# A change to a kernel

A Trainium2 kernel in raw Bass. Each change is traced through the code before it is run; then its result is given, and at the end why.

## The inputs

From the reference program:

~~~python
kernel_name = 'mk_vit_tower_cls_d4_tok_img1024_r4_e944b1'
~~~

The reference program's inputs, by name, type and shape:

~~~text
x: float32 [8, 256, 256, 1]
cls_tok: float32 [1, 1, 256]
L0_tok_Wa: float32 [1024, 1]
L0_tok_ba: float32 [1]
L0_tok_Wd1: float32 [3072, 3]
L0_tok_bd1: float32 [3]
L0_tok_Wd2: float32 [12288, 3]
L0_tok_bd2: float32 [3]
L0_tok_Wd3: float32 [49152, 3]
L0_tok_bd3: float32 [3]
L0_attn_Wk: float32 [64, 256]
L0_attn_Wv: float32 [64, 256]
L0_attn_Wq: float32 [64, 256]
L0_attn_Wg: float32 [1, 256]
L0_attn_bg: float32 [1]
L0_attn_Wo: float32 [256, 64]
L0_ffn_norm_scale: float32 [256]
L0_ffn_w_router: float32 [8, 256]
L0_ffn_w_up: float32 [8, 1024, 256]
L0_ffn_w_down: float32 [8, 256, 512]
L1_attn_Wq_down: float32 [256, 1024]
L1_attn_Wk_down: float32 [256, 1024]
L1_attn_Wv_down: float32 [256, 1024]
L1_attn_Wq_up_c: float32 [64, 8]
L1_attn_Wq_up_e: float32 [64, 8]
L1_attn_Wk_up_c: float32 [64, 8]
L1_attn_Wk_up_e: float32 [64, 8]
L1_attn_Wv_up: float32 [64, 16]
L1_attn_Wc: float32 [256, 256]
L1_ffn_w_router: float32 [16, 256]
L1_ffn_gate_up_proj: float32 [16, 256, 1024]
L1_ffn_down_proj: float32 [16, 512, 256]
L1_ffn_w_gate: float32 [512, 256]
L1_ffn_w_up: float32 [512, 256]
L1_ffn_w_down: float32 [256, 512]
L2_attn_Win_f: float32 [1024, 256]
L2_attn_convw_f: float32 [512, 4]
L2_attn_convb_f: float32 [512]
L2_attn_Wx_f: float32 [80, 512]
L2_attn_Wdt_f: float32 [512, 16]
L2_attn_bdt_f: float32 [512]
L2_attn_Alog_f: float32 [512, 32]
L2_attn_Dp_f: float32 [512]
L2_attn_Wout_f: float32 [256, 512]
L2_attn_ln_g_f: float32 [256]
L2_attn_ln_b_f: float32 [256]
L2_attn_Win_b: float32 [1024, 256]
L2_attn_convw_b: float32 [512, 4]
L2_attn_convb_b: float32 [512]
L2_attn_Wx_b: float32 [80, 512]
L2_attn_Wdt_b: float32 [512, 16]
L2_attn_bdt_b: float32 [512]
L2_attn_Alog_b: float32 [512, 32]
L2_attn_Dp_b: float32 [512]
L2_attn_Wout_b: float32 [256, 512]
L2_attn_ln_g_b: float32 [256]
L2_attn_ln_b_b: float32 [256]
L2_attn_Wfuse: float32 [256, 512]
L2_attn_bfuse: float32 [256]
L2_ffn_gate_w: float32 [8, 256]
L2_ffn_down_w: float32 [8, 64, 256]
L2_ffn_down_b: float32 [8, 64]
L2_ffn_up_w: float32 [8, 256, 64]
L2_ffn_up_b: float32 [8, 256]
L3_attn_W_Q: float32 [256, 256]
L3_attn_W_K: float32 [256, 256]
L3_attn_W_V: float32 [256, 256]
L3_attn_W_K_prime: float32 [256, 256]
L3_attn_W_O: float32 [256, 256]
L3_attn_alpha: float32 []
L3_ffn_router_w: float32 [32, 256]
L3_ffn_router_b: float32 [32]
L3_ffn_weights1: float32 [32, 256, 64]
L3_ffn_bias1: float32 [32, 64]
L3_ffn_weights2: float32 [32, 64, 256]
L3_ffn_bias2: float32 [32, 256]
~~~

## The kernel

This version passes the check below. Parts that the changes do not touch are left out, as marked.

~~~python
from contextlib import ExitStack
import numpy as np
import concourse.bass as bass
from concourse import mybir
F32 = mybir.dt.float32
BF16 = mybir.dt.bfloat16
U32 = mybir.dt.uint32
ALU = mybir.AluOpType
ACT = mybir.ActivationFunctionType
AX = mybir.AxisListType.X
P = 128
B = 8
# ... lines 13 to 15 left out
T = IMG + 1
TP = 3 * P
BANK = 512
NEG = -1.0e30
# ... lines 20 to 26 left out
class Link:
    def __init__(self, eng, sem):
        self.eng, self.sem, self.i, self.per, self.k, self.done = eng, sem, None, 0, 0, 0
# ... lines 30 to 35 left out
        self.done, self.k, self.i, self.per = self.done + self.k, 0, i, per
    def leave(self, rounds):
        assert self.k == self.per, (self.k, self.per)
        self.done, self.k, self.i = self.done + rounds * self.per, 0, None
# ... lines 40 to 55 left out
def section_constants(nc, k, cls_tok):
    with nc.Block() as block:
# ... lines 58 to 70 left out
        def _(pool):
            pool.wait_ge(k.const_set, 1)
            nc.gpsimd.affine_select(out=k.ident[:], in_=k.ident[:], compare_op=ALU.not_equal, fill=1.0,
                                    base=0, pattern=[[-1, P]], channel_multiplier=1).then_inc(k.const_set, 1)
            pool.wait_ge(k.const_set, 2)
def section_tokens(nc, k, img, wa, wd, tok_b):
# ... lines 77 to 81 left out
    with ExitStack() as ctx:
        sb = lambda name, shape: ctx.enter_context(nc.sbuf_tensor("tok_" + name, shape, F32))
# ... lines 84 to 95 left out
        ex = sb("ex", [P, 20])
# ... lines 97 to 102 left out
        sigs = img_in, w_in, dots, summed, logits, exped, rec_done, out_done, tok_in = tuple(
            signal(nc, k.sems, "tok_" + n) for n in ("img_in", "w_in", "dots", "summed", "logits", "exped", "rec_done", "out_done", "tok_in"))
        with nc.Block() as block:
            @block.sync
            def _(sp):
                sp.dma_start(pix[:], img).then_inc(img_in, 16)
                for g in range(4):
                    for l in (1, 2, 3):
                        sp.dma_start(w[l][G * g:G * g + G], wd[l]).then_inc(w_in, 16)
                    sp.dma_start(wca[G * g:G * g + G], wa).then_inc(w_in, 16)
                sp.dma_start(bias[:], tok_b.partition_broadcast(P)).then_inc(w_in, 16)
# ... lines 114 to 125 left out
            def _(act):
                act.wait_ge(logits, 1)
                nc.scalar.activation(ex[:], lg[:], ACT.Exp).then_inc(exped, 1)
            @block.vector
            def _(dve):
# ... lines 131 to 156 left out
                dve.wait_ge(w_in, 16 * 17)
# ... lines 158 to 216 left out
def layer_norm(nc, k, block, first=0):
    sq, rstd, ps = [k.ln_sq, k.ln_cen], k.ln_rstd, k.ln_ps
    def tensor(pe, use=None):
# ... lines 220 to 242 left out
    def scalar(act):
# ... lines 244 to 249 left out
        def root(i):
# ... lines 251 to 255 left out
            nc.scalar.activation(rstd[:], rstd[:], ACT.Exp, scale=-0.5).then_inc(k.ln_std, 1)
# ... lines 257 to 261 left out
    def vector(dve, use=None):
# ... lines 263 to 278 left out
def section_memory(nc, k, wqv, wk, wg, bg, wo):
# ... lines 280 to 284 left out
    with ExitStack() as ctx:
        sb = lambda name, shape: ctx.enter_context(nc.sbuf_tensor("mem_" + name, shape, F32))
# ... lines 287 to 303 left out
        with nc.Block() as block:
            @block.sync
            def _(sp):
                for dst, src in ((w_g[:], wg), (nbg[:], bg.partition_broadcast(P)), (w_qv[:], wqv), (w_k[:], wk), (w_o[:], wo)):
                    sp.dma_start(dst, src).then_inc(s["w_in"], 16)
                clear_stale(sp, k)
            @block.gpsimd
            def _(pool):
                for i in range(B):
                    pool.wait_ge(s["decays"], i + 1)
                    for t in range(2):
                        part = dec[:, i % 2, t * T:t * T + P]
                        ins = nc.gpsimd.affine_select(out=part, in_=part, compare_op=ALU.is_ge, fill=0.0, base=0,
                                                      pattern=[[1, P]], channel_multiplier=-1)
                    ins.then_inc(s["masked"], 1)
            @block.tensor
            def _(pe):
# ... lines 321 to 377 left out
                pe.wait_ge(s["w_in"], 16 * 5)
# ... lines 379 to 391 left out
            def _(act):
# ... lines 393 to 404 left out
                def decay(i):
                    act.wait_ge(s["cols"], i + 1)
                    nc.scalar.activation(dec[:, i % 2, :], dec[:, i % 2, :], ACT.Exp).then_inc(s["decays"], 1)
# ... lines 408 to 415 left out
                nc.scalar.activation(gate[:], p_z[0:B, 0:T], ACT.Exp, bias=nbg[0:B, :], scale=-1.0).then_inc(s["exp_gate"], 1)
# ... lines 417 to 428 left out
            def _(dve):
# ... lines 430 to 434 left out
                def weigh(i):
                    dve.wait_ge(s["scored"], i + 1)
                    dve.wait_ge(s["masked"], i + 1)
# ... lines 438 to 447 left out
                dve.wait_ge(s["w_in"], 16 * 5)
# ... lines 449 to 469 left out
U = B * G
NB, NE = 6, 4
# ... lines 472 to 516 left out
def section_lat(nc, k, con, fold, w_o, rope, normed):
    scale = 1.0 / DH ** 0.5
    SW = 3 * P
    open_section(nc, k, "lat")
    with ExitStack() as ctx:
        sb = lambda name, shape, dt=F32: ctx.enter_context(nc.sbuf_tensor("lat_" + name, shape, dt))
        ps = lambda name, shape: ctx.enter_context(nc.psum_tensor("lat_" + name, shape, F32))
        wq, wk = sb("wq", [P, C, 2 * P]), sb("wk", [P, C, 2 * P])
        wv, wo = sb("wv", [P, C, D]), sb("wo", [P, 2, D])
        fd, fu = sb("fd", [P, 3, HEADS // 2, D]), sb("fu", [P, 3 * 2 * DH])
        q, kk = sb("q", [P, NB, T]), sb("k", [P, NB, T])
        qt, kt = sb("qt", [P, 2, T]), sb("kt", [P, 2, T])
        va, vr = sb("va", [P, 2, 4 * 272]), sb("vr", [HEADS, 2, D])
# ... lines 530 to 540 stand in the diff
        plq, pn = sb("plq", [HEADS, T]), sb("pn", [HEADS, T])
# ... lines 542 to 548 stand in the diff
        order = lat_slots()
        n_in = 4
        vas = va.rearrange("p i (x w) -> p i x w", w=272)
        eye16 = k.ident[0:HEADS, 0:HEADS]
        partner = [n ^ 1 if n % DH >= 8 else n for n in range(32)]
        def group(u):
            return 2 * (u % 2) + u % G // 2
        def done(eng, *key):
            eng.wait_ge(s["done"], order[key][0] + 1)
        def read_out(eng, *key):
            eng.wait_ge(free[order[key][1]], order[key][2] + 1)
        def bank(*key):
            slot = order[key][1]
            return pairs[:, slot] if slot < 2 else small[:, slot - 2]
        def released(ins, *key):
            ins.then_inc(free[order[key][1]], 1)
        with nc.Block() as block:
            @block.sync
            def _(sp):
                ld = lambda dst, src: sp.dma_start(dst, src).then_inc(s["w_in"], 16)
                sp.dma_start(fu[:], fold[3]).then_inc(s["fq_in"], 16)
                for j, sem in enumerate((s["fq_in"], s["fk_in"], s["fv_in"])):
# ... lines 571 to 577 left out
            def _(pool):
                link = Link(pool, k.pool_link)
                def last_token(i):
                    pool.wait_ge(k.ln_free, i + 2)
                    if i >= 2:
                        read_out(pool, "vl", i - 2)
                    nc.gpsimd.tensor_copy(xl[:, i % 2], k.x[:, :, i, T - 1:T].broadcast_to([P, C, HEADS])).then_inc(s["xl_in"], 1)
                def turn(pair, tile, name):
                    read_out(pool, name, pair)
                    link(nc.gpsimd.tensor_tensor(tile[:, 1, :], tile[:, 1, :], rp[:, 1, :], ALU.mult))
                    nc.gpsimd.tensor_tensor(tile[:, 0, :], tile[:, 0, :], tile[:, 1, :], ALU.add).then_inc(s[name + "_sum"], 1)
                def last_columns(u):
                    i, g = u // G, u % G
                    if i >= 2:
                        read_out(pool, "lq", i - 2)
                    pool.wait_ge(s["q_in"], u // 2 + 1)
                    hs = slice(J4 * group(u), J4 * group(u) + J4)
                    nc.gpsimd.tensor_tensor(qb[:, i % 2, g, hs], bm[:], q[:, u % NB, T - 1:T].broadcast_to([P, J4]), ALU.mult).then_inc(s["qb_in"], 1)
                for tile in (mp, qb):
                    nc.gpsimd.memset(tile[:], 0.0)
                nc.gpsimd.memset(va[:], 1.0)
# ... lines 599 to 612 stand in the diff
                def take(*key):
                    n, slot, before = order[key]
                    assert n == taken[0], (key, n, taken[0])
                    taken[0] += 1
                    if before:
                        pe.wait_ge(free[slot], before)
                    return bank(*key)
                def given(ins):
                    ins.then_inc(s["done"], 1)
                ln_tensor(pe)
                for m in range(3):
                    pe.wait_ge(s[("fq_in", "fk_in", "fv_in")[m]], 32 if m == 0 else 16)
# ... lines 625 to 629 left out
                pe.wait_ge(s["w_in"], 16 * n_in)
# ... lines 631 to 634 left out
                pe.wait_ge(s["masked"], 1)
                pe.wait_ge(s["built"], 1)
# ... lines 637 to 648 left out
                def project_last_value(i):
                    dst = take("vl", i)
                    pe.wait_ge(s["xl_in"], i + 1)
# ... lines 652 to 654 left out
                def on_diagonal(scores_):
                    return scores_[:, 0:SW].rearrange("p (t k) -> p t k", k=P)[:, 0:3:2, :]
                def scores(u, jp):
                    row, col = 0 <= u + 2 < U, 0 <= u < U
                    if row:
                        pe.wait_ge(s["q_in"], (u + 2) // 2 + 1)
                        pe.wait_ge(s["k_in"], (u + 2) // 2 + 1)
                        dst1 = take("s1", u + 2, jp)
                    if col:
                        read_out(pe, "m", u)
                        dst2 = take("s2", u, 1 - jp)
                    b1, b2 = (u + 2) % NB, u % NB
                    for t in range(2):
                        for o in range(2):
                            if row:
                                r = slice(32 * (2 * jp + o), 32 * (2 * jp + o) + 32)
                                w = (t + 1) * P
                                ins1 = nc.tensor.matmul(dst1[:, o, t * P:t * P + w], q[r, b1, t * P:t * P + P], kk[r, b1, 0:w], start=(t == 0), stop=False)
                        for o in range(2):
# ... lines 674 to 685 stand in the diff
                        given(ins2)
                def maxima(u):
                    dst = take("m", u)
                    pe.wait_ge(s["mp_in"], u + 1)
                    for t in range(2):
                        ins = nc.tensor.transpose(dst[:, t * P:t * P + P], mp[:, u % 2, t].rearrange("p j w -> p (j w)"), k.ident[:])
                    given(ins)
                def values(u):
                    i = u // G
# ... lines 695 to 702 stand in the diff
                            for o in range(2):
                                j = 2 * jp + o
                                at = t * 544 + (J4 * group(u) + j) * 32
                                q0 = t * P
                                ins = nc.tensor.matmul(po[32 * j:32 * j + 32, u % 2, q0:256], va[:, i % 2, at:at + 32], ex[:, e, o, t * 256:t * 256 + 256 - q0], start=(t == 0), stop=(t == 1))
                    ins.then_inc(s["av_done"], 1)
                def last_query(i):
                    dst = take("lq", i)
                    pe.wait_ge(s["qb_in"], (i + 1) * G)
                    for g in range(G):
                        ins = nc.tensor.matmul(dst[0:HEADS, 0:T], qb[:, i % 2, g, :], kk[:, (i * G + g) % NB, :], start=(g == 0), stop=(g == G - 1))
                    given(ins)
                def last_turn(i):
                    dst = take("lt", i)
                    pe.wait_ge(s["pn_in"], i + 1)
# ... lines 718 to 734 left out
                def outward(i, c):
                    dst = take("w", i, c)
                    read_out(pe, "le", i)
                    pe.wait_ge(s["og_in"], (i + 1) * G)
# ... lines 739 to 770 left out
            def _(act):
                ln_scalar(act)
                act.wait_ge(s["masked"], 1)
                def take_query(pair):
                    act.wait_ge(s["q_sum"], pair + 1)
                    for r in range(2):
                        ins = nc.scalar.activation(q[:, (2 * pair + r) % NB, :], qt[:, 0, :], ACT.Copy, scale=ind[:, r, 0:1])
                    ins.then_inc(s["q_in"], 1)
                def take_key(pair):
                    act.wait_ge(s["k_sum"], pair + 1)
                    for r in range(2):
                        ins = nc.scalar.activation(kk[:, (2 * pair + r) % NB, :], kt[:, 0, :], ACT.Identity, bias=ind[:, r, 1:2], scale=ind[:, r, 0:1])
                    ins.then_inc(s["k_in"], 1)
                def take_value(i):
                    done(act, "v", i)
                    if i >= 2:
                        read_out(act, "lo", i - 2)
                    released(nc.scalar.copy(vas[:, i % 2, :, 0:256].rearrange("p x (h w) -> p x h w", w=32)[:, :, :, 0:DH], bank("v", i)[:].rearrange("p (x h d) -> p x h d", x=4, d=DH)), "v", i)
                def take_last_value(i):
                    done(act, "vl", i)
                    if i >= 2:
                        read_out(act, "lo", i - 2)
                    released(nc.scalar.copy(vr[:, i % 2, :], bank("vl", i)[0:HEADS, 0:D]), "vl", i)
                def weigh(u, jp):
# ... lines 795 to 801 stand in the diff
                        act.wait_ge(s["og_in"], u - 2)
                    nc.scalar.copy(os_[:, u % 3, :], po[:, u % 2, 0:256]).then_inc(s["os_in"], 1)
                def invert(u):
                    act.wait_ge(s["spread_in"], u + 1)
                    r = rc[:, u % 2, :]
                    nc.scalar.activation(r, r, ACT.Ln).then_inc(s["log_in"], 1)
                    act.wait_ge(s["log_in"], u + 1)
                    nc.scalar.activation(r, r, ACT.Exp, scale=-1.0).then_inc(s["inv_in"], 1)
                def weigh_last_query(i):
                    done(act, "lq", i)
                    act.wait_ge(s["nlq_in"], i + 1)
                    released(nc.scalar.activation(plq[:], bank("lq", i)[0:HEADS, 0:T], ACT.Exp, bias=nlq[:, i % 2:i % 2 + 1], scale=scale), "lq", i)
# ... lines 814 to 833 left out
            def _(dve):
# ... lines 835 to 842 left out
                dve.wait_ge(s["built"], 1)
                for m in range(3):
                    for c in range(C):
                        done(dve, "fold", m, c)
                        src = bank("fold", m, c)
                        if m == 2:
                            ins = nc.vector.tensor_copy(wv[:, c, :], src[:, 0:D])
                        else:
                            for r in range(2):
# ... lines 852 to 859 stand in the diff
                        dve.wait_ge(s[name + "_in"], pair)
                    src = bank(name, pair)[:, 0:T]
                    nc.vector.tensor_tensor(tile[:, 0, :], src, rp[:, 0, :], ALU.mult)
                    released(nc.vector.stream_shuffle(tile[:, 1, :], src, partner), name, pair)
                def row_maxima(u, jp):
                    done(dve, "s1", u, jp)
                    src = bank("s1", u, jp)
                    js, at = slice(2 * jp, 2 * jp + 2), DH - DH * (u % 2)
# ... lines 868 to 870 left out
                    released(nc.vector.tensor_reduce(mp[:, u % 2, 1, js, at], src[:, :, P:3 * P], AX, ALU.max), "s1", u, jp)
                    if jp:
                        read_out(dve, "s1", u, jp)
                        dve.sem_inc(s["mp_in"], 1)
                def lower_query(u):
                    done(dve, "m", u)
                    released(nc.vector.tensor_tensor(q[:, u % NB, 0:256], q[:, u % NB, 0:256], bank("m", u)[:, 0:256], ALU.subtract), "m", u)
                def spread_sums(u):
                    dve.wait_ge(s["os_in"], u + 1)
                    if u >= 2:
                        dve.wait_ge(s["og_in"], u - 1)
                    nc.vector.stream_shuffle(rc[:, u % 2, :], os_[:, u % 3, :], [DH - DH * (u % 2)] * 32).then_inc(s["spread_in"], 1)
                def scale_values(u):
                    i, w, r = u // G, u % G // 2, u % 2
                    dve.wait_ge(s["inv_in"], u + 1)
# ... lines 886 to 890 left out
                    ins.then_inc(s["og_in"], 1)
                def last_query_max(i):
                    done(dve, "lq", i)
                    link(nc.vector.tensor_reduce(mlq[:], bank("lq", i)[0:HEADS, 0:T], AX, ALU.max))
                    nc.vector.tensor_scalar(nlq[:, i % 2:i % 2 + 1], mlq[:], -scale, None, ALU.mult).then_inc(s["nlq_in"], 1)
                def last_query_norm(i):
# ... lines 897 to 899 left out
                    nc.vector.tensor_scalar(pn[:], plq[:], slq[:, 0:1], None, ALU.mult).then_inc(s["pn_in"], 1)
# ... lines 901 to 917 left out
                for u in range(-4, U + 5):
                    i, g = u // G, u % G
                    row = 0 <= u + 2 < U
# ... lines 921 to 997 left out
def section_duo(nc, k, con, w_q, w_k, w_k2, w_v, w_o, alpha):
    A, LR = 2, 64
    scale = 1.0 / DH ** 0.5
    open_section(nc, k, "duo")
    with ExitStack() as ctx:
        sb = lambda name, shape, dt=F32: ctx.enter_context(nc.sbuf_tensor("duo_" + name, shape, dt))
# ... lines 1004 to 1006 left out
        q, kk = sb("q", [P, NB, T]), sb("k", [P, NB, A, T])
# ... lines 1008 to 1013 left out
        ex = sb("ex", [P, NE, 2, 512])
# ... lines 1015 to 1035 left out
        def done(eng, *key):
            eng.wait_ge(s["done"], order[key][0] + 1)
        def read_out(eng, *key):
            eng.wait_ge(free[order[key][1]], order[key][2] + 1)
        def bank(*key):
            slot = order[key][1]
            return pairs[:, slot] if slot < 2 else small[:, slot - 2]
        def released(ins, *key):
            ins.then_inc(free[order[key][1]], 1)
        def own(r):
            return sel[:, 8 * r:8 * r + 8].rearrange("p (g j) -> p g j", j=J4).unsqueeze(3).broadcast_to([LR, 2, J4, DH])
        with nc.Block() as block:
            @block.sync
            def _(sp):
                ld = lambda dst, src: sp.dma_start(dst, src).then_inc(s["w_in"], 16)
# ... lines 1051 to 1059 left out
            def _(pool):
                def last_token(i):
                    pool.wait_ge(k.ln_free, i + 2)
                    if i >= 2:
                        read_out(pool, "vl", i - 2)
                    nc.gpsimd.tensor_copy(xl[:, i % 2], k.x[:, :, i, T - 1:T].broadcast_to([P, C, LR])).then_inc(s["xl_in"], 1)
                def last_value(i):
                    read_out(pool, "vl", i)
                    if i >= 2:
                        pool.wait_ge(s["av_done"], (i - 1) * G * A)
# ... lines 1070 to 1073 left out
                def last_columns(u):
                    i, g = u // G, u % G
                    if i >= 2:
                        read_out(pool, "lq", i - 2)
                        read_out(pool, "lk", u - 2 * G)
                    read_out(pool, "q", u // 2)
                    for a in range(A):
                        read_out(pool, "k", u // 2, a)
                    hs = slice(J4 * group(u), J4 * group(u) + J4)
                    nc.gpsimd.tensor_tensor(qb[:, i % 2, g, hs], bm[:], q[:, u % NB, T - 1:T].broadcast_to([P, J4]), ALU.mult)
                    for a in range(A):
                        ins = nc.gpsimd.tensor_tensor(kb[:, i % 2, g, a, hs], bm[:], kk[:, u % NB, a, T - 1:T].broadcast_to([P, J4]), ALU.mult)
                    ins.then_inc(s["kb_in"], 1)
                for tile in (mp, qb, kb):
                    nc.gpsimd.memset(tile[:], 0.0)
                nc.gpsimd.memset(va[:], 1.0).then_inc(s["built"], 1)
                pool.wait_ge(s["built"], 1)
# ... lines 1091 to 1099 left out
            def _(pe):
# ... lines 1101 to 1108 left out
                def given(ins):
                    ins.then_inc(s["done"], 1)
                ln_tensor(pe)
                pe.wait_ge(s["w_in"], 16 * n_in)
                pe.wait_ge(k.ln_free, B + 1)
                pe.wait_ge(s["ready"], 1)
                pe.wait_ge(s["built"], 1)
# ... lines 1116 to 1133 left out
                def project_last_value(i):
                    dst = take("vl", i)
                    pe.wait_ge(s["xl_in"], i + 1)
# ... lines 1137 to 1139 left out
                def scores(u, a, jp):
                    row, col = 0 <= u + 2 < U, 0 <= u < U
                    if row:
                        read_out(pe, "q", (u + 2) // 2)
                        read_out(pe, "k", (u + 2) // 2, a)
                        dst1 = take("s1", u + 2, a, jp)
                    if col:
                        read_out(pe, "m", u)
                        dst2 = take("s2", u, a, 1 - jp)
                    b1, b2 = (u + 2) % NB, u % NB
                    for t in range(2):
                        at = slice(t * 256, t * 256 + 256)
                        for o in range(2):
                            if row:
                                r = slice(32 * (2 * jp + o), 32 * (2 * jp + o) + 32)
                                ins1 = nc.tensor.matmul(dst1[:, o, at], q[r, b1, t * P:t * P + P], kk[r, b1, a, 0:256], start=True, stop=True)
                        for o in range(2):
                            if col:
                                r = slice(32 * (2 * (1 - jp) + o), 32 * (2 * (1 - jp) + o) + 32)
                                ins2 = nc.tensor.matmul(dst2[:, o, at], kk[r, b2, a, t * P:t * P + P], q[r, b2, 0:256], start=True, stop=True)
# ... lines 1160 to 1172 left out
                def maxima(u):
                    dst = take("m", u)
                    pe.wait_ge(s["mp_in"], u + 1)
# ... lines 1176 to 1183 left out
                def last_key_values(u):
                    i = u // G
                    if u >= 1:
                        pe.wait_ge(s["os_in"], u * A)
# ... lines 1188 to 1192 left out
                def values(u, a):
# ... lines 1194 to 1204 left out
                    ins.then_inc(s["av_done"], 1)
# ... lines 1206 to 1212 left out
                def last_turn(i):
                    dst = take("lt", i)
                    pe.wait_ge(s["pn_in"], i + 1)
# ... lines 1216 to 1232 left out
                def outward(i, c):
                    dst = take("w", i, c)
                    read_out(pe, "le", i)
                    pe.wait_ge(s["og_in"], (i + 1) * G)
# ... lines 1237 to 1278 left out
            def _(act):
# ... lines 1280 to 1302 left out
                def weigh(u, a, jp):
                    ua = u * A + a
                    done(act, "s2", u, a, jp)
                    if ua >= 2:
                        act.wait_ge(s["av_done"], ua - 1)
                    released(nc.scalar.activation(ex[:, (ua * 2 + 1 - jp) % NE], bank("s2", u, a, jp)[:], ACT.Exp, scale=scale), "s2", u, a, jp)
                def take_values(u, a):
                    ua = u * A + a
                    act.wait_ge(s["av_done"], ua + 1)
                    if u >= 3:
                        act.wait_ge(s["og_in"], u - 2)
                    nc.scalar.copy(os_[:, u % 3, a, :], po[:, a, 0:256]).then_inc(s["os_in"], 1)
                def logs(u):
                    act.wait_ge(s["spread_in"], u + 1)
                    r = rc[:, u % 2].rearrange("p a t -> p (a t)")
                    nc.scalar.activation(r, r, ACT.Ln).then_inc(s["log_in"], 1)
                def inverses(u):
                    act.wait_ge(s["log_in"], u + 1)
                    r = rc[:, u % 2].rearrange("p a t -> p (a t)")
                    nc.scalar.activation(r, r, ACT.Exp, scale=-1.0).then_inc(s["inv_in"], 1)
                def weigh_last_query(i):
                    done(act, "lq", i)
                    act.wait_ge(s["nlq_in"], i + 1)
                    released(nc.scalar.activation(plq[:], bank("lq", i)[0:LR, 0:T], ACT.Exp, bias=nlq[:, i % 2:i % 2 + 1], scale=scale), "lq", i)
                def weigh_last_key(u):
                    done(act, "lk", u)
                    if u >= 2:
                        act.wait_ge(s["av_done"], (u - 1) * A)
# ... lines 1331 to 1363 left out
            def _(dve):
# ... lines 1365 to 1378 left out
                dve.wait_ge(s["built"], 1)
                dve.wait_ge(s["w_in"], 16 * n_in)
# ... lines 1381 to 1389 left out
                def with_last_key(u):
# ... lines 1391 to 1400 left out
                    dve.sem_inc(s["mp_in"], 1)
# ... lines 1402 to 1404 left out
                def spread_sums(u):
                    dve.wait_ge(s["os_in"], (u + 1) * A)
                    if u >= 2:
                        dve.wait_ge(s["og_in"], u - 1)
                    nc.vector.stream_shuffle(rc[:, u % 2].rearrange("p a t -> p (a t)"), os_[:, u % 3].rearrange("p a t -> p (a t)"), [DH - DH * (u % 2)] * 32).then_inc(s["spread_in"], 1)
                def scale_first(u):
                    dve.wait_ge(s["inv_in"], u + 1)
                    if u:
                        dve.wait_ge(s["og_in"], u)
                    nc.vector.scalar_tensor_tensor(out=t1[:], in0=os_[:, u % 3, 0, :], scalar=alm[:, 0, u % 2:u % 2 + 1], in1=rc[:, u % 2, 0, :], op0=ALU.mult, op1=ALU.mult)
                def scale_second(u):
# ... lines 1416 to 1421 left out
                    nc.vector.tensor_tensor(dst, t1[:], t2[:], ALU.add).then_inc(s["og_in"], 1)
                def last_query_max(i):
                    done(dve, "lq", i)
                    link(nc.vector.tensor_reduce(mlq[:], bank("lq", i)[0:LR, 0:T], AX, ALU.max))
                    nc.vector.tensor_scalar(nlq[:, i % 2:i % 2 + 1], mlq[:], -scale, None, ALU.mult).then_inc(s["nlq_in"], 1)
                def last_query_norm(i):
# ... lines 1428 to 1430 left out
                    nc.vector.tensor_scalar(pn[:], plq[:], slq[:, 0:1], alr[:, 0:1], ALU.mult, ALU.mult).then_inc(s["pn_in"], 1)
# ... lines 1432 to 1448 left out
                for u in range(-4, U + 4):
                    i, g = u // G, u % G
                    row = 0 <= u + 2 < U
# ... lines 1452 to 1482 left out
DI, NS_, RK, KC = 512, 32, 16, 4
DJ = DI // P
# ... lines 1485 to 1487 left out
def section_mamba(nc, k, con, dirs, bfuse, normed=0):
# ... lines 1489 to 1491 left out
    with ExitStack() as ctx:
        sb = lambda name, shape, dt=F32: ctx.enter_context(nc.sbuf_tensor("ssm_" + name, shape, dt))
        ps = lambda name, shape: ctx.enter_context(nc.psum_tensor("ssm_" + name, shape, F32))
        w_in, w_x = sb("win", [P, C, 2 * DI]), sb("wx", [P, DJ, 2 * NS_ + RK])
# ... lines 1496 to 1511 left out
        eyeb = sb("eyeb", [3 * NS_, NS_], BF16)
# ... lines 1513 to 1521 left out
        py = ps("py", [P, 2, BANK])
# ... lines 1523 to 1562 left out
        with nc.Block() as block:
            @block.sync
            def _(sp):
# ... lines 1566 to 1569 left out
                for n, (dst, src) in enumerate(first):
                    sp.dma_start(dst, src).then_inc(s["w_first" if n < 2 else "w_in"], 16)
# ... lines 1572 to 1601 left out
            def _(pool):
# ... lines 1603 to 1614 left out
                def cut(u, m):
                    pool.wait_ge(s["part_set"], 2 * u + m + 1)
                    r = slice(0, NS_)
                    nc.gpsimd.tensor_tensor(rank[r, :], rank[r, :], part[:, m, :], ALU.subtract).then_inc(s["part_cut"], 1)
# ... lines 1619 to 1642 left out
                def last_token(u, v, d):
                    link = per_unit(pool, s["last_link"], u, 4)
                    nc.gpsimd.tensor_tensor(y_l[:, 1, :], uc2[:, v, :, L], cols[:, d, :, KC + 2], ALU.mult)
                    over_j = lambda ap: ap.unsqueeze(1).broadcast_to([P, DJ, NS_])
                    link(nc.gpsimd.tensor_tensor(t_l[:], dtu2[:, v, :, L:T].broadcast_to([P, DJ, NS_]), over_j(bc_l[:, v, 0]), ALU.mult))
                    pool.wait_ge(s["decay_l"], u + 1)
                    settle(pool, k)
                    link(nc.gpsimd.tensor_tensor(h_l[:, v], h_l[:, v], da_l[:], ALU.mult))
                    link(nc.gpsimd.tensor_tensor(t_l[:], t_l[:], h_l[:, v], ALU.add))
                    nc.gpsimd.tensor_tensor(t_l[:], t_l[:], over_j(bc_l[:, v, 1]), ALU.mult).then_inc(s["sum_l"], 1)
# ... lines 1653 to 1709 left out
            def _(pe):
                ln_tensor(pe)
                pe.wait_ge(s["w_first"], 16 * 2)
                def project(u, d, n):
                    pe.wait_ge(s["proj_free"], Turn(u, 8, 2)(n - 1))
                    for c in range(C):
                        row = k.x[:, c, bass.ds(image(u, d), 1), :].rearrange("p o t -> p (o t)")
# ... lines 1717 to 1855 left out
                pe.wait_ge(s["w_in"], 16 * 12)
# ... lines 1857 to 1878 left out
            def _(act):
# ... lines 1880 to 1907 left out
                def stack(u, v):
                    act.wait_ge(s["part_cut"], 2 * u + 2)
                    for m, src in enumerate((part[:, 0], part[:, 1], rank)):
                        at = slice(m * NS_, m * NS_ + NS_)
                        ins = nc.scalar.copy(bst2[at, v, :], src[0:NS_, :])
                    ins.then_inc(s["stacked"], 1)
# ... lines 1914 to 1972 left out
                def decay_last(u):
                    act.wait_ge(s["rate_l"], u + 1)
                    nc.scalar.activation(da_l[:], da_l[:], ACT.Exp).then_inc(s["decay_l"], 1)
# ... lines 1976 to 2037 left out
                act.wait_ge(s["w_in"], 16 * 12)
# ... lines 2039 to 2056 left out
            def _(dve):
# ... lines 2058 to 2062 left out
                dve.wait_ge(s["w_in"], 16 * 12)
                nc.vector.tensor_scalar_min(a_n[:], a_n[:], 83.0).then_inc(s["rates"], 1)
                nc.vector.tensor_copy(eyeb[:], eye3[:]).then_inc(s["eye_set"], 1)
# ... lines 2066 to 2082 left out
                def scale(u):
# ... lines 2084 to 2094 left out
                def product(u, v, p):
# ... lines 2096 to 2098 left out
                    b2 = pb[:, p % 4]
                    dve.wait_ge(s["b_done"], Turn(u, SUB)(p + 1))
                    nc.vector.tensor_tensor(b2, b2, dtu2[:, v, j:j + 1, 0:L].broadcast_to([P, 2, L]), ALU.mult).then_inc(s["b_set"], 1)
# ... lines 2102 to 2137 left out
def section_adapters(nc, k, w_g, w_d, b_d, w_u, b_u):
    E, BN = 8, 64
    HC = E * BN // P
    open_section(nc, k, "adapters")
    with ExitStack() as ctx:
        sb = lambda name, shape, dt=F32: ctx.enter_context(nc.sbuf_tensor("ada_" + name, shape, dt))
# ... lines 2144 to 2148 left out
        lg, ex, wt = sb("lg", [B, E]), sb("ex", [B, E]), sb("wt", [B, E])
# ... lines 2150 to 2158 left out
        py = k.ln_ps
        s = {n: signal(nc, k.sems, "ada_" + n) for n in "w_in pooled logits sm_in sm_out diag_set spread gates_set h_done h_act h_scaled y_done y_out".split()}
        ln_tensor, ln_scalar, ln_vector = layer_norm(nc, k, None)
        with nc.Block() as block:
            @block.sync
            def _(sp):
                for dst, src in ((wg[:], w_g), (wd[:], w_d), (wu[:], w_u), (bd[:], b_d), (bu[:], b_u), (iota[:], k.iota[0:E].partition_broadcast(P))):
                    sp.dma_start(dst, src).then_inc(s["w_in"], 16)
                clear_stale(sp, k)
            @block.tensor
            def _(pe):
# ... lines 2170 to 2186 left out
                pe.wait_ge(s["w_in"], 16 * 6)
# ... lines 2188 to 2201 left out
            def _(act):
                ln_scalar(act)
                act.wait_ge(s["sm_in"], 1)
                nc.scalar.activation(ex[:], lg[:], ACT.Exp).then_inc(s["sm_out"], 1)
                act.wait_ge(s["w_in"], 16 * 6)
# ... lines 2207 to 2216 left out
            def _(dve):
# ... lines 2218 to 2222 left out
                def scale(i):
# ... lines 2224 to 2237 left out
                dve.wait_ge(s["w_in"], 16 * 6)
# ... lines 2239 to 2278 left out
def section_sparse(nc, k, tag, E, top, w_router, w_up, w_down, b_router=None, scale=None, shared=False, ahead=0):
# ... lines 2280 to 2282 left out
    NBLK = (K * NTOK + E * (P - 1)) // P
# ... lines 2284 to 2291 left out
    with ExitStack() as ctx:
        sb = lambda name, shape, dt=F32: ctx.enter_context(nc.sbuf_tensor(tag + "_" + name, shape, dt))
# ... lines 2294 to 2303 left out
        inv, row = sb("inv", [P, 3, NBLK]), sb("row", [P, 2, NBLK])
# ... lines 2305 to 2364 left out
        with nc.Block() as block:
            @block.sync
            def _(sp):
# ... lines 2368 to 2370 left out
                if rms:
                    sp.dma_start(sc[:], scale).then_inc(s["r_in"], 16)
# ... lines 2373 to 2407 left out
            def _(pool):
# ... lines 2409 to 2414 left out
                def fetch(b):
                    if b >= XR:
                        pool.wait_ge(s["xt_ps"], b - XR + 1)
                    nc.gpsimd.indirect_dma_start(xr[:, b % XR], None, x_dram, bass.IndirectOffsetOnAxis(ap=row_x[:, b:b + 1], axis=0)).then_inc(xsem[b % XR], 16)
                def send(b):
# ... lines 2420 to 2422 left out
                    nc.gpsimd.indirect_dma_start(y_dram, bass.IndirectOffsetOnAxis(ap=row_y[:, b:b + 1], axis=0), yo[:, b % YR, :], None).then_inc(ysem[b % YR], 16)
# ... lines 2424 to 2579 left out
            def _(act):
# ... lines 2581 to 2586 left out
                def root(i):
# ... lines 2588 to 2595 left out
                    nc.scalar.activation(r, r, ACT.Exp, scale=-0.5).then_inc(s["std"], 1)
# ... lines 2597 to 2610 left out
                if glu:
                    act.wait_ge(s["gate_in"], 1)
                    nc.scalar.activation(gt[:, 2, :], gt[:, 2, :], ACT.Exp).then_inc(s["exp_in"], 1)
                def scale_tokens(chunks):
                    act.wait_ge(s["gate_set"], 1)
                    act.wait_ge(s["tok_out"], NCK)
                    for m in chunks:
                        w = chunk_width(m)
                        nc.scalar.activation(tok[0:w, m, rows], tok[0:w, m, rows], ACT.Copy, scale=gt[0:w, 0, m:m + 1]).then_inc(s["tok_set"], 1)
# ... lines 2620 to 2674 left out
            def _(dve):
# ... lines 2676 to 2803 left out
                def take_rows_of_slots():
# ... lines 2805 to 2810 left out
                    nc.vector.tensor_copy(row_x[:], row[:, K - 1, :]).then_inc(s["row_x_set"], 1)
# ... lines 2812 to 2814 left out
                    nc.vector.tensor_copy(row_y[:], row[:, 0, :]).then_inc(s["row_y_set"], 1)
# ... lines 2816 to 2883 left out
        sb = lambda name, shape, dt=F32: ctx.enter_context(nc.sbuf_tensor(name, shape, dt))
# ... lines 2885 to 2928 left out
def kmajor(w):
    K, M = w.shape
    return np.ascontiguousarray(w.reshape(K // P, P, M).transpose(1, 0, 2))
def kmajors(w):
    E, K, M = w.shape
    return np.ascontiguousarray(w.reshape(E, K // P, P, M).transpose(0, 2, 1, 3))
# ... lines 2935 to 2938 left out
    M = w.shape[1]
    return w.reshape(2, 2, J4, DH, M).transpose(1, 2, 0, 3, 4).reshape(2, P, M).transpose(1, 0, 2)
def rope_tables():
    freq = (1.0 / np.float32(10000.0) ** (np.arange(0, 8, 2, dtype=np.float32) / np.float32(8))).astype(np.float32)
    ang = np.arange(T, dtype=np.float32)[:, None] * freq[None, :]
    ang = np.concatenate([ang, ang], axis=1).T
    tab = np.zeros((2, DH, T), np.float32)
# ... lines 2946 to 2954 stand in the diff
        ind[:, r, :, r, 0] = 1
        for a in range(2):
            ind[:, 1 - r, a, r, 1 + a] = 1
    return ind.reshape(P, 2, 3)
def layouts(i):
    a = {}
    a["img"] = i["x"].reshape(2, 4, IMG, 32, 8).transpose(1, 3, 0, 4, 2).reshape(P, 2, 8, IMG)
# ... lines 2962 to 2966 left out
    a["tok_b"] = np.concatenate([i["L0_tok_bd1"], i["L0_tok_bd2"], i["L0_tok_bd3"], i["L0_tok_ba"]])
    a["mem_wqv"] = kmajor(np.concatenate([i["L0_attn_Wq"].T, i["L0_attn_Wv"].T], axis=1))
# ... lines 2969 to 2972 left out
    a["iota"] = np.arange(P, dtype=np.float32)
    a["tri"] = np.triu(np.ones((P, P), np.float32), 1)
# ... lines 2975 to 2980 left out
    shared_up = np.concatenate([i["L1_ffn_w_up"].T, i["L1_ffn_w_gate"].T], axis=1)
    a["moe1_up"] = kmajors(np.concatenate([np.concatenate([gu[:, :, 512:], gu[:, :, :512]], axis=2), shared_up[None]]))
    a["moe1_down"] = kmajors(np.concatenate([i["L1_ffn_down_proj"], i["L1_ffn_w_down"].T[None]]))
    down = lambda w: w.T.reshape(HEADS // 2, P, D).transpose(1, 0, 2)
    for n in "qkv":
        a["lat_%sd" % n] = down(i["L1_attn_W%s_down" % n])
    two = lambda w: np.concatenate([np.concatenate([w, np.zeros_like(w)], axis=1), np.concatenate([np.zeros_like(w), w], axis=1)])
    ups = [np.concatenate([i["L1_attn_W%s_up_c" % n], i["L1_attn_W%s_up_e" % n]], axis=1) for n in "qk"]
# ... lines 2989 to 2995 stand in the diff
        a["ssm_win_" + d] = kmajor(w["Win"].T)
        wx = w["Wx"].T
        a["ssm_wx_" + d] = kmajor(np.concatenate([wx[:, RK:], wx[:, :RK]], axis=1))
        a["ssm_wdt_" + d] = w["Wdt"].T
        a["ssm_wout_" + d] = kmajor(w["Wout"].T)
        a["ssm_wfu_" + d] = kmajor(i["L2_attn_Wfuse"][:, n * D:(n + 1) * D].T)
        a["ssm_cols_" + d] = np.concatenate([per(w[x]) for x in ("convw", "convb", "bdt", "Dp")], axis=2)
        a["ssm_alog_" + d] = per(w["Alog"])
        a["ssm_ln_" + d] = np.stack([w["ln_g"].reshape(C, P).T, w["ln_b"].reshape(C, P).T], axis=1)
    a["ssm_bfuse"] = i["L2_attn_bfuse"].reshape(C, P).T
    a["sel"] = np.tile(np.eye(NS_, dtype=np.float32), (3, 1))
# ... lines 3007 to 3016 left out
    sw = np.zeros((32, P, 2 * 64 + D + 1), np.float32)
# ... lines 3018 to 3033 left out
~~~

## The check

Each version is built for the chip and then run in the instruction-level simulator with its race detector on. The run must end, and the outputs must be finite and agree with the reference within bounds. A version can fail by a data race, a semaphore race, a deadlock, NaN or inf, wrong values, a read of memory that it has not written, or a refusal by the build. The simulator fills memory that was never written with NaN and refuses most reads of bytes that still belong to an earlier tile.

## Change 1, to the kernel above

~~~diff
--- before.py
+++ after.py
@@ -530,11 +530,11 @@
         xl = sb("xl", [P, 2, C, HEADS])
         qb = sb("qb", [P, 2, G, HEADS])
         mp = sb("mp", [P, 2, 2, J4, 32])
-        ex = sb("ex", [P, NE, 2, SW])
+        ex = sb("ex", [P, NE, 2, BANK])
         os_, rc = sb("os", [P, 3, 256]), sb("rc", [P, 2, 256])
         og, t1 = sb("og", [P, 2, 2, T]), sb("t1", [P, 256])
-        maskf = sb("maskf", [P, 2, P])
-        maskb, eyeb = sb("maskb", [P, 2, 2 * P], BF16), sb("eyeb", [P, P], BF16)
+        maskf = sb("maskf", [P, P])
+        maskb, eyeb = sb("maskb", [P, 2 * P], BF16), sb("eyeb", [P, P], BF16)
         ind, bm = sb("ind", [P, 2, 3]), sb("bm", [P, J4])
         rp = sb("rp", [P, 2, T])
         mlq, nlq, slq = sb("mlq", [HEADS, 1]), sb("nlq", [HEADS, 2]), sb("slq", [HEADS, 1])
@@ -542,7 +542,7 @@
         pt_, lm = sb("pt", [P, 3, HEADS]), sb("lm", [HEADS, 2, J4, 2, DH])
         pairs, small = ps("pairs", [P, 2, 2, BANK]), ps("small", [P, 2, BANK])
         po = k.ln_ps
-        names = "w_in fq_in fk_in fv_in done built masked xl_in qb_in q_sum k_sum q_in k_in mp_in spread_in log_in inv_in av_done os_in og_in nlq_in pn_in".split()
+        names = "w_in fq_in fk_in fv_in done built masked xl_in qb_in q_sum k_sum q_in k_in cut_in mp_in spread_in log_in inv_in av_done os_in og_in nlq_in pn_in".split()
         s = {n: signal(nc, k.sems, "lat_" + n) for n in names}
         free = [signal(nc, k.sems, "lat_free_" + n) for n in ("rows", "columns", "small0", "small1")]
         ln_tensor, ln_scalar, ln_vector = layer_norm(nc, k, None, normed)
@@ -599,14 +599,25 @@
                 nc.gpsimd.tensor_copy(eyeb[:], k.ident[:]).then_inc(s["built"], 1)
                 pool.wait_ge(s["built"], 1)
                 pool.wait_ge(s["masked"], 1)
+                def cut(u, jp):
+                    read_out(pool, "s2", u, jp)
+                    upper = ex[:, (2 * u + 1 - jp) % NE].rearrange("p o (t k) -> p (o t) k", k=2 * P)[:, :, 0:P]
+                    nc.gpsimd.affine_select(out=upper, in_=upper, compare_op=ALU.is_ge, fill=0.0, base=0, pattern=[[0, 4], [1, P]], channel_multiplier=-1).then_inc(s["cut_in"], 1)
                 last_token(0)
-                for pair in range(U // 2):
-                    if pair % 2 == 0 and pair // 2 + 1 < B:
-                        last_token(pair // 2 + 1)
-                    turn(pair, qt, "q")
-                    turn(pair, kt, "k")
-                    for u in (2 * pair, 2 * pair + 1):
-                        last_columns(u)
+                for u in range(-4, U):
+                    if u >= 0:
+                        cut(u, 1)
+                    if u % 2 == 1 and u + 3 < U:
+                        for x in (u + 3, u + 4):
+                            last_columns(x)
+                    if u >= 0:
+                        cut(u, 0)
+                    if u % 2 == 0 and u + 4 < U:
+                        pair = (u + 4) // 2
+                        if pair % 2 == 0 and pair // 2 + 1 < B:
+                            last_token(pair // 2 + 1)
+                        turn(pair, qt, "q")
+                        turn(pair, kt, "k")
             @block.tensor
             def _(pe):
                 taken = [0]
@@ -674,12 +685,10 @@
                             if col:
                                 r = slice(32 * (2 * (1 - jp) + o), 32 * (2 * (1 - jp) + o) + 32)
                                 q0 = t * P
-                                ins2 = nc.tensor.matmul(dst2[:, o, t * 256:t * 256 + 256 - q0], kk[r, b2, t * P:t * P + P], q[r, b2, q0:256], start=(t == 0), stop=False)
+                                ins2 = nc.tensor.matmul(dst2[:, o, t * 256:t * 256 + 256 - q0], kk[r, b2, t * P:t * P + P], q[r, b2, q0:256], start=(t == 0), stop=(t == 1))
                     for o in range(2):
                         if row:
-                            ins1 = nc.tensor.matmul(on_diagonal(dst1[:, o, :]), eyeb[:], maskb[:, 0, :], start=False, stop=True)
-                        if col:
-                            ins2 = nc.tensor.matmul(on_diagonal(dst2[:, o, :]), eyeb[:], maskb[:, 1, :], start=False, stop=True)
+                            ins1 = nc.tensor.matmul(on_diagonal(dst1[:, o, :]), eyeb[:], maskb[:], start=False, stop=True)
                     if row:
                         given(ins1)
                     if col:
@@ -695,8 +704,7 @@
                     if u >= 2:
                         pe.wait_ge(s["os_in"], u - 1)
                     read_out(pe, "v", i)
-                    read_out(pe, "s2", u, 1)
-                    read_out(pe, "s2", u, 0)
+                    pe.wait_ge(s["cut_in"], 2 * u + 2)
                     for t in range(2):
                         for jp in (1, 0):
                             e = (2 * u + 1 - jp) % NE
@@ -795,7 +803,7 @@
                     done(act, "s2", u, jp)
                     if u >= 2:
                         act.wait_ge(s["av_done"], u - 1)
-                    released(nc.scalar.activation(ex[:, (2 * u + 1 - jp) % NE], bank("s2", u, jp)[:, :, 0:SW], ACT.Exp, scale=scale), "s2", u, jp)
+                    released(nc.scalar.activation(ex[:, (2 * u + 1 - jp) % NE, :, 0:SW], bank("s2", u, jp)[:, :, 0:SW], ACT.Exp, scale=scale), "s2", u, jp)
                 def take_values(u):
                     act.wait_ge(s["av_done"], u + 1)
                     if u >= 3:
@@ -852,8 +860,8 @@
                                 ins = nc.vector.tensor_copy((wq, wk)[m][:, c, :].rearrange("p (h r d) -> p h r d", r=2, d=DH)[:, :, r, :], src[:, P * r:P * r + P].rearrange("p (h d) -> p h d", d=DH))
                         released(ins, "fold", m, c)
                 dve.wait_ge(s["w_in"], 16 * n_in)
-                nc.vector.tensor_copy(maskb[:, :, 0:P], maskf[:])
-                nc.vector.tensor_copy(maskb[:, :, P:2 * P], maskf[:]).then_inc(s["masked"], 1)
+                nc.vector.tensor_copy(maskb[:, 0:P], maskf[:])
+                nc.vector.tensor_copy(maskb[:, P:2 * P], maskf[:]).then_inc(s["masked"], 1)
                 def split(pair, tile, name):
                     done(dve, name, pair)
                     if pair:
@@ -2946,9 +2954,8 @@
     tab[0, 0:8], tab[0, 8:16] = 1, np.cos(ang)
     tab[1, 8:16] = np.sin(ang) * np.array([-1, 1] * 4, np.float32)[:, None]
     return np.tile(tab, (1, 8, 1)).transpose(1, 0, 2)
-def diagonal_masks():
-    mask = np.triu(np.full((P, P), NEG, np.float32), 1)
-    return np.stack([mask, mask.T], axis=1)
+def diagonal_mask():
+    return np.triu(np.full((P, P), NEG, np.float32), 1)
 def pair_constants():
     ind = np.zeros((J4, 2, DH, 2, 3), np.float32)
     for r in range(2):
@@ -2989,7 +2996,7 @@
     a["lat_up"] = np.concatenate([two(w) for w in (*ups, i["L1_attn_Wv_up"])], axis=1)
     a["lat_o"] = pair_rows(i["L1_attn_Wc"])
     a["rope"] = rope_tables()
-    a["mask"], a["pair"] = diagonal_masks(), pair_constants()
+    a["mask"], a["pair"] = diagonal_mask(), pair_constants()
     per = lambda v: v.reshape(DJ, P, -1).transpose(1, 0, 2)
     for n, d in enumerate("fb"):
         w = {x: i["L2_attn_%s_%s" % (x, d)] for x in "Win convw convb Wx Wdt bdt Alog Dp Wout ln_g ln_b".split()}
~~~

### Trace

1. The hunks, in order.
 - Buffers: `ex` grows from [P, NE, 2, 384] to [P, NE, 2, 512]. `maskf` and `maskb` lose their second mask.
 - `names` gains `cut_in`.
 - GpSimd gains `cut(u, jp)`, and its loop over pairs becomes a loop over u from -4 to U-1.
 - `scores`: the s2 group ends at t == 1 and the second mask matmul is gone.
 - `values` waits on `cut_in` in place of two `read_out` calls on s2.
 - `weigh` writes `ex[..., 0:SW]`.
 - DVE copies into the 2-D `maskb`. The host builds one mask, [P, P].

2. Space. `ex` adds 4 * 2 * 128 * 4 = 4096 bytes per partition. `maskf` gives back 512 and `maskb` 512, so the net growth is 3072. The largest visible tile, `fd`, is 3 * 8 * 256 * 4 = 24576 bytes, and the two of `q`/`k` are 12336 together. The full total cannot be formed, but the growth is small beside the roughly 208 KiB the Trainium skill calls usable on its SBUF page.

3. Does the view in `cut` address the right elements? `"p o (t k) -> p (o t) k"` with k = 256 needs the o step to be twice the t step. It is 512 = 2 * 256 with the new BANK width; with 384 it would not merge. `[:, :, 0:P]` gives four blocks: columns 0:128 and 256:384 for each o. `weigh` writes 0:384, so every element read by the select is written. Columns 384:512 are never written and never read: `values` reads 0:256 at t = 0 and 256:384 at t = 1.

4. Is the kept triangle right? The s2 tile has keys on partitions and queries on columns. At t = 0 columns 0:128 are queries 0..127 against keys 0..127; at t = 1 columns 256:384 are queries 128..255 against keys 128..255. `pattern=[[0, 4], [1, P]]`, `channel_multiplier=-1`, `is_ge` keeps column minus partition >= 0, so query >= key. The old `mask.T` put NEG exactly where column < partition, whose Exp is 0; the fill is 0.0. The operand is SBUF, legal for GpSimd, and `section_memory` uses the same instruction after an Exp.

5. Can the unmasked Exp give inf before the cut? `lower_query` subtracts the causal maximum, so a future key can score above it. The result is exp(scale * difference), scale = 1/sqrt(DH), and overflow needs a scaled difference near 88. Nothing printed suggests scores of that size, though the input lines are not there to bound it.

6. PSUM groups. `start=(t == 0)` clears the bits of the bank of that o. The t = 1 matmul goes to columns 256:384 without start and finds the bits clear, so it overwrites. Columns 0:256 hold the t = 0 product. The removed matmul only added the mask. `given(ins2)` now marks the o = 1, t = 1 matmul, the last s2 matmul in issue order; the TensorE page says matmuls complete in program order. `ins2` is bound whenever `col` is true.

7. The row mask. `maskb[:]` is [P, 256] and `on_diagonal` selects blocks 0 and 2 of 128, which is 256 columns. Row scores at t = 1 occupy 128:384, their diagonal being 256:384. `mask` is -1e30 where column > partition, right for queries on partitions. DVE fills 0:P and P:2P from `maskf` [P, P]. The load of `maskf` is in left-out lines; source and destination both become [P, P].

8. Data order on `ex`. The `scores` call with jp = 0 fills s2(u, 1), then jp = 1 fills s2(u, 0); the cuts run in that order. For u = 0, cut(0, 1) takes slot 0 and cut(0, 0) slot 1, matching `weigh`'s `(2 * u + 1 - jp) % NE`. `cut` first does `read_out(pool, "s2", u, jp)`, which ScalarE raises on completion. `values(u)` waits for `cut_in` 2u + 2: 2 at u = 0, 34 at u = 16, 64 at u = 31. The total of cuts is 64. That wait covers the two dropped ones, since each cut waited for its Exp. Reuse: `weigh(2)` writes slots 0 and 1 after `av_done` >= 1, hence after `values(0)` and both cuts of 0. No race.

9. Coverage of the new loop. U = 32. u = -4 does last_token(1) and turns of pair 0; u = -3 does last_columns 0 and 1; u = -2 pair 1; u = 0 cut, cut, last_token(2), pair 2; u = 1 cut, columns 4 and 5, cut. In the middle, u = 14 turns pair 9 and u = 15 does columns 18 and 19. At the end u = 26 turns pair 15 and u = 27 does columns 30 and 31. All 16 pairs, 32 columns and tokens 0..7 occur once, in the old relative order within each kind.

10. Does moving `last_columns` break a read of `q`? It reads column T - 1, while `lower_query` writes only 0:256. Slot reuse is by unit x + 6: unit 6, pair 3, is written after turn(3) at u = 2, while columns 0 were read at u = -3, earlier on the same queue. The turn chain includes settled links and PE projections. `qb` reuse keeps its `read_out` on lq.

11. Can the new order deadlock? turn(pair) stands after cut(2*pair - 4, 0). That cut needs s2 of unit 2*pair - 4, from a `scores` step that asks rows of pair - 1 only. The next step, u = 2*pair - 3, asks row 2*pair - 1, again pair - 1. Pair itself is first asked at u = 2*pair - 2, two steps later. Example: turn(2) follows cut(0, 0); `scores(0)` and `scores(1)` need `q_in` 2, and `scores(2)` needs 3.
 `last_columns(4)` at u = 1 needs `q_in` 3, which ScalarE gives after turn(2), already issued at u = 0. `last_query(i)` needs columns 4i + 3, issued after cut(4i - 1, 1). The ScalarE and TensorE loop bodies, which place `take_query` and `last_query` among `weigh` and `scores`, are left out; the visible dependence graph has slack and no cycle.

12. The riskiest new access is GpSimd's in-place write to `ex` between Exp and the value matmuls, closed by `pe.wait_ge(s["cut_in"], 2 * u + 2)`. The remaining exposure is a hang if a left-out loop asks for a pair too early. No printed line does so, and the interleaving of cuts with turns looks consistent at every traced trip. The forecast is that the version passes.

Verdict before the run: it passes the check (chance of passing: 77 in 100).

### Result

The version failed with a data race.

~~~text
PsumBankConflict: PSUM bank conflict (core 0): DVE READ(lat_pairs) and the earlier PE WRITE(lat_pairs) both use PSUM bank 2, partitions 0-31, and nothing orders them: the earlier instruction is PE instruction #1366 and engine DVE is only synchronized with PE instructions through #1365.
Prior Instruction I-5296 :  PE Matmult out=[dt.float32@lat_pairs_set:[[2048, 128], [256, 2], [1, 128]]] in=[dt.bfloat16@lat_maskb_set:[[256, 128], [1, 256]], dt.bfloat16@lat_eyeb_set:[[128, 128], [1, 128]]] start_tensor_calc=False stop_tensor_calc=True tile_size=(128, 128) tile_position=(0, 0) 
Current Instruction I-7731 : DVE TensorReduce wait:S[lat_free_small1]>=6 out=[dt.float32@lat_mp_set+16:[[512, 128], [32, 2]]] in=[dt.float32@lat_pairs_set:[[2048, 128], [512, 2], [1, 128]]] op=AluOpType.max axis=AxisListType.X 
~~~

## Trying a fix

PE #1366 is a row mask matmul, `eyeb` times `maskb` into `lat_pairs`; the `TensorReduce` is `row_maxima`, covered only through #1365. `scores` takes `s1` before `s2`, so, with n the `order` number of `s1`, `done` waits for n + 1 and, for `s2`, n + 2. These counts hold only if `ins1` completes first. The change leaves `ins2` on the column matmul at t = 1, o = 1, while `ins1` is a mask matmul behind it. When `row` and `col` both hold, the `s2` increment brings the count to n + 1 and DVE reads while the masks are still being written. Removing the column mask set this off. The repair must issue the last row mask before the last column matmul; exchanging the takes would contradict the assertion on `order`. The printed `scores` of `section_duo` keeps rows ahead of columns.

~~~diff
--- before.py
+++ after.py
@@ -683,11 +683,10 @@
                                 ins1 = nc.tensor.matmul(dst1[:, o, t * P:t * P + w], q[r, b1, t * P:t * P + P], kk[r, b1, 0:w], start=(t == 0), stop=False)
                         for o in range(2):
+                            if row and t:
+                                ins1 = nc.tensor.matmul(on_diagonal(dst1[:, o, :]), eyeb[:], maskb[:], start=False, stop=True)
                             if col:
                                 r = slice(32 * (2 * (1 - jp) + o), 32 * (2 * (1 - jp) + o) + 32)
                                 q0 = t * P
                                 ins2 = nc.tensor.matmul(dst2[:, o, t * 256:t * 256 + 256 - q0], kk[r, b2, t * P:t * P + P], q[r, b2, q0:256], start=(t == 0), stop=(t == 1))
-                    for o in range(2):
-                        if row:
-                            ins1 = nc.tensor.matmul(on_diagonal(dst1[:, o, :]), eyeb[:], maskb[:], start=False, stop=True)
                     if row:
                         given(ins1)
~~~

At t = 1 each row mask now precedes the column matmul of the same o, after both row products of its bank. `ins1` is therefore the mask at o = 1 and `ins2` the matmul behind it, so the two increments arrive in the order of the takes. Counts, space and accumulated values stay the same. The remaining risk is a fault that the early stop hid, such as a deadlock between the new GpSimd order and left-out loops; a pass is likelier. Chance of passing: 77 in 100.

The patched version passed the check.

The run confirms the reordering. The patch cures the fault and keeps the change; the o = 1 column matmul now waits behind both masks. The left-out TensorE and ScalarE loops of `section_lat` stay unread, and the version was not run on a chip. The `TensorReduce` in the message reads columns 0:128, so it is taken to be one of the left-out lines of `row_maxima`, behind the printed `done`. The sentence above that the repair "must issue the last row mask before the last column matmul" is too strong: exchanging the takes would also keep the counts if the left-out `lat_slots` were changed to number `s2` first.

## Why change 1 failed

All TensorE results for these banks count on one semaphore, so the increments have to complete in the order of the `take` calls. Matmuls complete in program order, as step 6 says. Before the change both carriers stood in the trailing loop, `ins1` just before `ins2`.

A chip can meet the fault: by the Trainium skill's PSUM page, a TensorE write and a VectorE read in one bank and quadrant at once raise a collision.

The trace in hindsight. Step 6 stopped short. It says "`given(ins2)` now marks the o = 1, t = 1 matmul, the last s2 matmul in issue order". That is true, but only s2 matmuls were compared. It was assumed without checking that `ins1` still completes first. Its sentence "The removed matmul only added the mask" is false for o = 1, where that matmul also carried the `s2` increment.

Step 7 checked the mask's columns but not when the mask lands relative to the s1 signal. Step 8's "No race" covers `ex` only, and step 11 looked for cycles, not for early increments.

Step 12 is false where it names a hang as the remaining exposure: the early increment on `s["done"]` was open too, and the forecast rested on missing it. Step 5 left overflow without a bound, as it says; the patched version's pass supports the finding only for the test's inputs.

To carry over. When an edit adds, drops or moves an instruction that carries an increment on a semaphore shared by several results, list the carriers in the order in which they are sure to complete, which for TensorE matmuls is issue order. Then check for each wait that every increment it does not count is ordered after the increments it counts, or after the wait itself.
